# A change to a kernel

A Trainium2 kernel in raw Bass. Each change is traced through the code before it is run; then its result is given, and at the end why.

## The inputs

From the reference program:

~~~python
kernel_name = 'mk_vit_tower_d4_tok_img512_r4_fbfe20'
~~~

The reference program's inputs, by name, type and shape:

~~~text
x: float32 [64, 3, 96, 96]
L0_tok_w: float32 [128, 768]
L0_tok_b: float32 [128]
L0_attn_w_qkv: float32 [384, 128]
L0_attn_w_proj: float32 [128, 128]
L0_attn_b_proj: float32 [128]
L0_attn_ln_gamma: float32 [128]
L0_attn_ln_beta: float32 [128]
L0_ffn_rw: float32 [7, 128]
L0_ffn_rb: float32 [7]
L0_ffn_w1: float32 [8, 128, 512]
L0_ffn_b1: float32 [8, 512]
L0_ffn_w2: float32 [8, 512, 128]
L0_ffn_b2: float32 [8, 128]
L1_attn_W_in: float32 [128, 772]
L1_attn_conv_w: float32 [512, 4]
L1_attn_conv_b: float32 [512]
L1_attn_dt_bias: float32 [4]
L1_attn_A_log: float32 [4]
L1_attn_D_skip: float32 [4]
L1_attn_gnorm_w: float32 [256]
L1_attn_W_out: float32 [256, 128]
L1_attn_n1_g: float32 [128]
L1_attn_n1_b: float32 [128]
L1_attn_ffn_w1: float32 [128, 512]
L1_attn_ffn_b1: float32 [512]
L1_attn_ffn_w2: float32 [512, 128]
L1_attn_ffn_b2: float32 [128]
L1_attn_n3_g: float32 [128]
L1_attn_n3_b: float32 [128]
L1_ffn_Wr: float32 [128, 8]
L1_ffn_br: float32 [8]
L1_ffn_W1: float32 [8, 128, 512]
L1_ffn_b1: float32 [8, 512]
L1_ffn_W2: float32 [8, 512, 128]
L1_ffn_b2: float32 [8, 128]
L2_attn_WQ: float32 [8, 128, 64]
L2_attn_WV: float32 [8, 128, 64]
L2_attn_WU: float32 [512, 128]
L2_ffn_Wg: float32 [128, 8]
L2_ffn_W1: float32 [8, 128, 256]
L2_ffn_b1: float32 [8, 256]
L2_ffn_W2: float32 [8, 256, 128]
L2_ffn_b2: float32 [8, 128]
L3_attn_wq: float32 [8, 64, 16]
L3_attn_wk: float32 [8, 64, 16]
L3_attn_wv: float32 [8, 64, 16]
L3_attn_wo: float32 [128, 512]
L3_attn_gamma: float32 [128]
L3_attn_beta: float32 [128]
L3_ffn_r_w1: float32 [128, 32]
L3_ffn_r_b1: float32 [32]
L3_ffn_r_w2: float32 [32, 3]
L3_ffn_r_b2: float32 [3]
L3_ffn_wq0: float32 [128, 128]
L3_ffn_wk0: float32 [128, 128]
L3_ffn_wv0: float32 [128, 128]
L3_ffn_wo0: float32 [128, 128]
L3_ffn_wq1: float32 [128, 128]
L3_ffn_wk1: float32 [128, 64]
L3_ffn_wv1: float32 [128, 64]
L3_ffn_wo1: float32 [128, 128]
L3_ffn_wq2: float32 [128, 128]
L3_ffn_wk2: float32 [128, 16]
L3_ffn_wv2: float32 [128, 16]
L3_ffn_wo2: float32 [128, 128]
~~~

## The kernel

This version passes the check below. Parts that the changes do not touch are left out, as marked.

~~~python
from contextlib import ExitStack, contextmanager
import numpy as np
import concourse.bass as bass
from concourse import mybir
F32 = mybir.dt.float32
BF16 = mybir.dt.bfloat16
F32R = mybir.dt.float32r
ALU = mybir.AluOpType
ACT = mybir.ActivationFunctionType
AX = mybir.AxisListType.X
BATCH = 64
S = 36
D = 128
# ... lines 14 to 16 left out
P = TB * S
G = -(-BATCH // TB)
# ... lines 19 to 23 left out
NT = BATCH * S // 128
# ... lines 25 to 27 left out
def steps(eng, step, depth, count=G):
# ... lines 29 to 46 left out
class Weights:
    def __init__(self, wv, scale, wqk=None, wo=None, fold=None):
        self.wqk, self.wv, self.wo, self.scale, self.fold = wqk, wv, wo, scale, fold
# ... lines 50 to 73 left out
def patch_phase(nc, m, io):
    with ExitStack() as ctx:
        sem = ctx.enter_context(semaphores(nc, m, "tok"))
# ... lines 77 to 96 left out
        def _(pe):
# ... lines 98 to 110 left out
            def turn(n):
                c, k = CHUNKS[n]
                pe.wait_ge(biased, n + 1)
                at_least(pe, h_ready, n - 1)
                for g in range(k):
                    mm = pe.transpose(m.bank[2 + n % 2][0:P, g * D:(g + 1) * D],
                                      hT[:, n % 2, g * P:(g + 1) * P], m.ident[:, :])
                mm.then_inc(turned, 1)
# ... lines 119 to 124 left out
        def _(act):
# ... lines 126 to 132 left out
            for n, (c, k) in enumerate(CHUNKS):
                act.wait_ge(proj_psum, n + 1)
                at_least(act, turned, n - 1)
                act.activation(hT[:, n % 2, 0:k * P], m.bank[n % 2][:, 0:k * P], ACT.Identity,
                               bias=m.col("tok_b")).then_inc(biased, 1)
# ... lines 138 to 146 left out
class Taps:
    def __init__(self, nc, m, ctx, io):
        self.m, self.io = m, io
        self.win = ctx.enter_context(nc.sbuf_tensor("ss_win", [128, 6 * 128], F32))
        self.wtp = ctx.enter_context(nc.sbuf_tensor("ss_wtp", [128, 2, TAPS, 512], F32R))
        self.raw = m.YT[:, 0:TAPS * 512].rearrange("p (t n) -> p t n", t=TAPS)
    def begin(self, sem):
        self.loaded, self.steps, self.made = sem("taps_loaded"), sem("taps_steps"), sem("taps_made")
# ... lines 155 to 159 left out
    def scalar(self, act):
        pass
    def piece(self, pool, k):
        pool.wait_ge(self.loaded, 32)
        one = self.m.one.broadcast_to([128, 512])
        if k < TAPS:
# ... lines 166 to 168 left out
            pool.wait_ge(self.steps, 2 * k + 2)
            pool.tensor_tensor(self.wtp[:, 1, k, :], self.raw[:, k, :], self.wtp[:, 0, k, :], ALU.subtract).then_inc(self.made, 1)
class Fold:
    def __init__(self, nc, m, ctx, io):
        self.m, self.io = m, io
        self.wqk = ctx.enter_context(nc.sbuf_tensor("a2_wqk", [128, 1, 512], F32))
        self.wo = ctx.enter_context(nc.sbuf_tensor("a2_wo", [128, D], F32))
        self.f_in = m.YT[:, 0:128 + 256 + 256 + 4 * 128 + 4 * 128]
# ... lines 177 to 188 left out
    def scalar(self, act):
        act.wait_ge(self.psum, 1)
        act.activation(self.wqk[:, 0, 256:512], self.m.bank[0][:, 0:256], ACT.Copy).then_inc(self.copied, 1)
        act.wait_ge(self.psum, 2)
        act.activation(self.wo[:, :], self.m.bank[1][:, 0:D], ACT.Copy).then_inc(self.copied, 1)
    def piece(self, pool, k):
        if k == 0:
# ... lines 196 to 203 stand in the diff
        self.m, self.bias, self.func, self.experts, self.chunks, self.lead = m, bias, func, experts, chunks, lead
        self.w, self.b1, self.b2, self.router = (io[f"{name}_w1"], io[f"{name}_w2"]), io[f"{name}_b1a"], io[f"{name}_b2t"], io[f"{name}_router"]
        self.nb = len(BLOCKS)
        self.last = experts * self.nb
        self.ring = (lead + 1) * chunks
# ... lines 209 to 212 left out
        self.xt_psum, self.x_high, self.x_split = sem("xt_psum"), sem("x_high"), sem("x_split")
        self.lg_psum, self.lg_part, self.lg_ready = sem("lg_psum"), sem("lg_part"), sem("lg_ready")
        self.hid_psum, self.hid_full, self.hid_high, self.hid_low = sem("hid_psum"), sem("hid_full"), sem("hid_high"), sem("hid_low")
        self.y_psum, self.y_used, self.summed = sem("y_psum"), sem("y_used"), sem("summed")
        self.gs_ready, self.gt_psum, self.gt_ready, self.g_stored = sem("gs_ready"), sem("gt_psum"), sem("gt_ready"), sem("g_stored")
        self.g_loaded, self.lazied = [sem(f"g_loaded{k}") for k in range(4)], sem("lazied")
        self.back_psum, self.h_done = sem("back_psum"), sem("h_done")
        n = chunks * 128
# ... lines 221 to 234 left out
        self.gates_first, self.gates_middle, self.gates_last = gates(m, sem, sb)
# ... lines 236 to 292 left out
    def split(self, pool, e, k):
        high, low = self.wp[k][:, e % 2, 0, :], self.wp[k][:, e % 2, 1, :]
# ... lines 295 to 297 left out
    def stats(self, dve, g):
        dve.bn_stats(self.x_bn[:, g, :], self.m.H[:, g * D:(g + 1) * D])
        dve.drain()
        dve.bn_aggr(self.x_mv[:, g, :], self.x_bn[:, g, :]).then_inc(self.x_stats, 1)
    def normalise(self, pool, g):
# ... lines 303 to 308 left out
        pool.tensor_scalar(self.m.XN[:, g * D:(g + 1) * D], self.m.H[:, g * D:(g + 1) * D], self.x_mv[:, g, 0:1], r,
                           ALU.subtract, ALU.mult).then_inc(self.xn_ready, 1)
    def turn(self, pe, g, psum):
        pe.wait_ge(self.xn_ready, g + 1)
        pe.transpose(psum, self.m.XN[:, g * D:(g + 1) * D], self.m.ident[0:P, 0:P]).then_inc(self.xt_psum, 1)
    def high(self, act, g, psum, turned):
        act.wait_ge(self.xt_psum, turned)
        act.activation(self.xp[:, 0, g * P:(g + 1) * P], psum, ACT.Copy).then_inc(self.x_high, 1)
    def low(self, dve, g, psum, copied):
        dve.wait_ge(self.x_high, copied)
        dve.tensor_tensor(self.xp[:, 1, g * P:(g + 1) * P], psum, self.xp[:, 0, g * P:(g + 1) * P], ALU.subtract).then_inc(self.x_split, 1)
    def tiles_of(self, groups):
        return min(NT, groups * P // 128)
    def route(self, pe, first, end, psum, base):
        if first == end:
            return
        pe.wait_ge(self.r_split, 1)
        pe.wait_ge(self.x_split, self.groups_in(end))
        for t in range(first, end):
            out = psum[:, (t - base) * 16:(t - base + 1) * 16]
            pe.matmul(out, self.xp[:, 0, t * 128:(t + 1) * 128], self.wrp[:, :, :].rearrange("p a e -> p (a e)"), start=True, stop=False,
                      skip_group_check=True)
# ... lines 331 to 343 stand in the diff
                mm = pe.matmul(self.m.quad_bank[:, q % 4, 0:w], self.wp[0][:, e % 2, a, c * 128:(c + 1) * 128],
                               self.xp[:, b, t0:t0 + w], start=((a, b) == PARTS[0]), stop=((a, b) == PARTS[-1]))
            mm.then_inc(self.hid_psum, 1)
    def down(self, pe, i):
# ... lines 348 to 351 left out
        for c in range(self.chunks):
            q = i * self.chunks + c
# ... lines 354 to 357 left out
        for c in range(self.chunks):
            q = i * self.chunks + c
# ... lines 360 to 362 left out
        mm.then_inc(self.y_psum, 1)
    def gelu(self, act, i, c):
        e, n, t0, w = self.block(i)
        q = i * self.chunks + c
        if q == 0:
            act.wait_ge(self.b_loaded, 32)
        act.wait_ge(self.hid_psum, q + 1)
        at_least(act, self.hid_low, q - 3)
        act.activation(self.full[:, q % 4, 0:w], self.m.quad_bank[:, q % 4, 0:w], self.func,
                       bias=self.b1s[:, e * self.chunks + c:e * self.chunks + c + 1]).then_inc(self.hid_full, 1)
    def gelu_high(self, act, i, c):
        e, n, t0, w = self.block(i)
        q = i * self.chunks + c
        act.wait_ge(self.hid_full, q + 1)
        at_least(act, self.y_psum, i - self.lead)
        act.activation(self.hi[:, q % self.ring, 0:w], self.full[:, q % 4, 0:w], ACT.Copy).then_inc(self.hid_high, 1)
    def hidden(self, act, i):
        for c in range(self.chunks):
            self.gelu(act, i, c)
# ... lines 382 to 390 stand in the diff
            dve.tensor_tensor(self.lo[:, q % self.ring, 0:w], self.full[:, q % 4, 0:w], self.hi[:, q % self.ring, 0:w],
                              ALU.subtract).then_inc(self.hid_low, 1)
    def raw(self, dve, n):
# ... lines 394 to 396 left out
        dve.wait_ge(self.y_psum, n + 1)
        dve.tensor_scalar(self.sums[:, t0:t0 + w], self.y_bank(n)[:, 0:w], self.b2s[:, 0:1], None, ALU.add).then_inc(self.y_used, 1)
    def take_gates(self, eng, e, n):
        k = self.gate_at(e, n)
        eng.wait_ge(self.g_loaded[k % 4], 16 * (k // 4 + 1))
# ... lines 402 to 408 left out
    def gated(self, dve, i):
        e, n, t0, w = self.block(i)
        k = self.take_gates(dve, e, n)
        dve.wait_ge(self.y_psum, i + 1)
# ... lines 413 to 425 left out
    def logits(self, dve, psum, first, end, part):
        dve.wait_ge(self.lg_psum, end)
        lg = self.m.LG[:, first * 8:end * 8].rearrange("p (g e) -> p g e", e=8)
        both = psum[:, 0:(end - first) * 16].rearrange("p (g a e) -> p g a e", a=2, e=8)
        dve.tensor_tensor(lg, both[:, :, 0, :], self.bias.unsqueeze(1).broadcast_to([128, end - first, 8]), ALU.add).then_inc(self.lg_part, 1)
        dve.wait_ge(self.lg_part, part)
        dve.tensor_tensor(lg, lg, both[:, :, 1, :], ALU.add).then_inc(self.lg_ready, 1)
    def gpsimd(self, pool):
        for e in range(1, self.experts):
# ... lines 435 to 438 left out
            if self.aside is not None and e > 2:
                self.aside.piece(pool, e - 3)
    def tensor(self, pe, ups, downs):
        m, nb = self.m, self.nb
        def turn_gates():
            pe.wait_ge(self.gs_ready, 1)
            for k in range(2):
                mm = pe.transpose(m.bank[1][0:4 * NT, k * 128:(k + 1) * 128], self.gs[:, 4 * k:4 * k + 4, :].rearrange("p e t -> p (e t)"), m.ident[:, :])
            mm.then_inc(self.gt_psum, 1)
        def back(j):
            c, k = CHUNKS[j]
            pe.wait_ge(self.summed, self.last - 2 * nb + min(nb, -(-(c + k) * P // 512)))
            at_least(pe, self.h_done, j - 1)
            for g in range(k):
                tokens = min(P, NT * 128 - (c + g) * P)
                mm = pe.transpose(m.bank[j % 2][0:tokens, g * D:(g + 1) * D], self.sums[:, (c + g) * P:(c + g) * P + tokens], m.ident[:, :])
            mm.then_inc(self.back_psum, 1)
        for i in range(downs, self.last):
# ... lines 457 to 463 stand in the diff
                self.aside.tensor(pe)
            if i > self.last - nb:
                back(i - (self.last - nb) - 1)
        for j in range(nb - 1, len(CHUNKS)):
            keep_busy(pe, m, m.quad_bank[:, 0, :], 1)
            back(j)
# ... lines 470 to 481 stand in the diff
            dve.wait_ge(self.back_psum, j + 1)
            full = k if (c + k) * P <= NT * 128 else k - 1
            h = m.H[:, c * D:(c + full) * D]
            ins = dve.tensor_tensor(h, h, m.bank[j % 2][0:P, 0:full * D], ALU.add)
            if full < k:
                rows = NT * 128 - (c + full) * P
# ... lines 488 to 504 stand in the diff
            self.gated(dve, i)
            if i > nb and e < self.experts - 1:
                self.add(dve, i - 1)
            if e == self.experts - 1:
# ... lines 509 to 515 left out
        dve.wait_ge(self.h_done, len(CHUNKS))
def attention_phase(nc, m, name, w, hd=HD, ending="add", early=None, follow=None, channel_stats=None):
# ... lines 518 to 522 left out
    rounds = 2 * tiles // 4
    head_at = [n % tiles * heads_tile + n // tiles for n in range(NH)]
    post_norm = ending == "post_norm"
# ... lines 526 to 534 stand in the diff
        w_loaded = sem("w_loaded")
        stat_chain = sem("stat_chain")
        var_eps = sem("var_eps")
# ... lines 538 to 548 left out
        exps = sem("exps")
# ... lines 550 to 554 left out
        o_done = sem("o_done")
        y_psum = sem("y_psum")
        y_done = sem("y_done")
# ... lines 558 to 561 left out
        wo = sb("wo", [128, D]) if not w.fold else w.fold.wo
# ... lines 563 to 578 left out
        oT = sb("oT", [128, P])
# ... lines 580 to 583 left out
        if post_norm:
            xres_ready = sem("xres_ready")
            post_stats = sem("post_stats")
            post_eps = sem("post_eps")
            post_rstd = sem("post_rstd")
            post_normed = sem("post_normed")
            post_scaled = sem("post_scaled")
            h_done = sem("h_done")
            yt = sb("yt", [P, 2, D])
            bnb = sb("bnb", [P, 2, 6])
            mvb = sb("mvb", [P, 2, 2])
            veb = sb("veb", [P, 2, 1])
            rstdb = sb("rstdb", [P, 2, 1])
        xbank, obank, ptbank, sbank = m.bank[0], m.bank[2], m.bank[3], m.quad_bank
        qkbank = [m.bank[1], m.quad_bank[:, 2, :]][0:rounds]
        o_at, z_at = obank[:, 0:P], obank[:, P:2 * P]
        scores = sbank[0:P, 0:heads_tile, 0:tiles * P].rearrange("p b (s j) -> p b s j", s=tiles)
# ... lines 601 to 606 stand in the diff
        @block.sync
        def _(sp):
            if not w.fold:
                sp.dma_start(wqk[:, :, :], w.wqk).then_inc(w_loaded, 16)
                sp.dma_start(wo[:, :], w.wo).then_inc(w_loaded, 16)
# ... lines 612 to 618 left out
        def _(pool):
            def step(t, par):
# ... lines 621 to 629 left out
                if post_norm and live(t, 1):
                    g = t - 1
                    pool.wait_ge(xn_ready, g + 1)
                    pool.tensor_tensor(m.XN[:, bass.ts(g, D)], xn[:, q, :], m.row("a0_b_proj"), ALU.add).then_inc(xres_ready, 1)
                if post_norm and live(t, 6):
                    g = t - 6
                    pool.wait_ge(post_normed, g + 1)
                    pool.tensor_tensor(yt[:, par, :], yt[:, par, :], m.row("a0_gamma"), ALU.mult).then_inc(post_scaled, 1)
                    pool.wait_ge(post_scaled, g * 2 + 1)
                    pool.tensor_tensor(yt[:, par, :], yt[:, par, :], m.row("a0_beta"), ALU.add).then_inc(post_scaled, 1)
                    pool.wait_ge(post_scaled, g * 2 + 2)
                    h = m.H[:, bass.ts(g, D)]
                    pool.tensor_tensor(h, h, yt[:, par, :], ALU.add).then_inc(h_done, 1)
                if post_norm and live(t, 5):
                    g = t - 5
                    pool.wait_ge(post_stats, g * 2 + 2)
                    pool.tensor_tensor(veb[:, q, :], mvb[:, q, 1:2], m.eps[0:P, :], ALU.add).then_inc(post_eps, 1)
                    pool.wait_ge(post_eps, g + 1)
                    pool.tensor_tensor(rstdb[:, q, :], veb[:, q, :], m.mhalf[0:P, :], ALU.pow).then_inc(post_rstd, 1)
                if mix is not None:
                    if t == 1:
                        mix.split_router(pool)
                    if t == 2:
                        mix.split_up(pool, 0)
                    if t == 3:
# ... lines 655 to 661 stand in the diff
        @block.tensor
        def _(pe):
            if marked:
# ... lines 665 to 671 left out
            def probabilities(g, q, half):
                pe.wait_ge(exps, g * 2 + (half + 1))
# ... lines 674 to 687 left out
            def scores_half(g, q, half):
                pe.wait_ge(qk_ready, g * rounds + rounds)
                at_least(pe, exps, g * 2 + (half - 1))
                banks = range(heads_tile // 2 * half, heads_tile // 2 * (half + 1))
                if mix is not None and half:
                    mix.route(pe, routed_by(g + 2), routed_by(g + 3), lg_at, 0)
# ... lines 694 to 702 left out
            def step(t, par):
                q = 1 - par
                if live(t, 3):
# ... lines 706 to 713 stand in the diff
                    pe.wait_ge(xn_ready, g + 1)
                    at_least(pe, v_ready, g - 1)
                    pe.transpose(xbank[:, 0:P], xn[:, par, :], m.ident[0:P, 0:P]).then_inc(xt_psum, 1)
# ... lines 717 to 724 left out
                if live(t, 5):
                    g = t - 5
                    pe.wait_ge(o_done, g + 1)
# ... lines 728 to 733 left out
                    if ending == "channels":
                        pe.matmul(xbank[:, 0:P], wo[:, :], oT[:, :], start=True, stop=True).then_inc(y_psum, 1)
                    else:
                        pe.matmul(xbank[0:P, 0:D], oT[:, :], wo[:, :], start=True, stop=True).then_inc(y_psum, 1)
# ... lines 738 to 742 left out
                if live(t, 3):
                    g = t - 3
                    if live(t, 5):
                        pe.wait_ge(y_done, g - 1)
# ... lines 747 to 750 left out
                    for tile in range(tiles if w.wv is None and not w.fold else 0):
                        mm = pe.transpose(xbank[0:P, tile * 128:(tile + 1) * 128], qk[:, q, tiles + tile, :], m.ident[:, :])
                    if w.wv is not None:
                        mm = pe.matmul(xbank[0:P, 0:NH * hd], xT[:, q, :], wv[:, 0, :], start=True, stop=True)
# ... lines 755 to 759 left out
                if live(t, 4):
                    g = t - 4
                    at_least(pe, o_done, g)
# ... lines 763 to 766 left out
                    for s in range(2):
                        for j in range(NH // 2):
# ... lines 769 to 794 stand in the diff
            act.wait_ge(pads_set, 1)
            def turned(g, par, half):
# ... lines 797 to 800 left out
            def exponentials(g, q, half):
# ... lines 802 to 804 left out
                for n in range(4 * half, 4 * half + 4):
                    e = act.activation(E[:, q, n, :], scores[:, n // tiles, n % tiles, :], ACT.Exp, scale=w.scale,
                                       bias=shift[:, q, n:n + 1], accum_out=total[:, q, n:n + 1])
                e.then_inc(exps, 1)
# ... lines 809 to 815 left out
            def step(t, par):
                q = 1 - par
                if live(t, 2):
# ... lines 819 to 821 left out
                    act.activation(xT[:, par, :], xbank[:, 0:P], ACT.Copy).then_inc(xt_ready, 1)
                for i, g in enumerate(turned_in(t)):
                    mix.high(act, g, turn_at(i), turned_by(t))
# ... lines 825 to 832 left out
                if live(t, 3):
# ... lines 834 to 836 left out
                    act.activation(v[:, q, :, 0:4:3, :], xbank[0:P, 0:NH * hd].rearrange("p (j s c) -> p j s c", s=2, c=HD),
                                   ACT.Copy).then_inc(v_ready, 1)
                if live(t, 2) and rounds == 2:
# ... lines 840 to 855 stand in the diff
            dve.drain().then_inc(pads_set, 1)
            if marked:
# ... lines 858 to 860 left out
            def maxima(g, q, half):
# ... lines 862 to 868 left out
                at_least(dve, exps, (g - 1) * 2)
                dve.tensor_scalar(shift[:, q, 4 * half:4 * half + 4], top, -w.scale, None, ALU.mult).then_inc(shift_ready, 1)
            def step(t, par):
# ... lines 872 to 919 left out
                if live(t, 0):
# ... lines 921 to 923 left out
                    dve.bn_stats(bn6[:, par, :], m.H[:, bass.ts(g, D)]).then_inc(stat_chain, 1)
                    dve.drain()
                    dve.bn_aggr(mv[:, par, :], bn6[:, par, :]).then_inc(stat_chain, 1)
                if channel_stats is not None and live(t, 6):
                    dve.wait_ge(y_done, t - 5)
                    channel_stats(dve, t - 6)
                if mix is not None and t == G + 3:
                    mix.logits(dve, lg_at, 0, early_tiles, 1)
                if mix is not None and 0 <= t - 7 < G:
                    dve.wait_ge(h_done, t - 6)
                    mix.stats(dve, t - 7)
                if post_norm and live(t, 5):
                    g = t - 5
                    dve.wait_ge(y_done, g + 1)
                    dve.bn_stats(bnb[:, q, :], yt[:, q, :]).then_inc(post_stats, 1)
                    dve.drain()
                    dve.bn_aggr(mvb[:, q, :], bnb[:, q, :]).then_inc(post_stats, 1)
                if live(t, 4):
                    g = t - 4
                    dve.wait_ge(o_psum, g + 1)
                    at_least(dve, o_done, g)
                    dve.tensor_copy(recT[:, :], z_at).then_inc(o_read, 1)
# ... lines 946 to 958 stand in the diff
    last = G + 3
    turned_in = lambda t: [t - 4] if 4 <= t < G else [G - 4, G - 3] if t == G else [t - 3] if t > G else []
    turned_by = lambda t: min(G, max(0, t - 3)) if t < G else t - 2
    W = QUAD * P
    with ExitStack() as ctx:
        sem = ctx.enter_context(semaphores(nc, m, name))
        sb = lambda s, shape, dt=F32: ctx.enter_context(nc.sbuf_tensor(f"{name}_{s}", shape, dt))
# ... lines 966 to 972 left out
        s_psum, shift_ready, exps, rec_ready, normed = sem("s_psum"), sem("shift_ready"), sem("exps"), sem("rec_ready"), sem("normed")
        pt_psum, pt_ready, v_psum, v_ready = sem("pt_psum"), sem("pt_ready"), sem("v_psum"), sem("v_ready")
        o_psum, o_done, y_psum, y_done = sem("o_psum"), sem("o_done"), sem("y_psum"), sem("y_done")
        wp = weights.parts
        wo = sb("wo", [128, tiles, D])
# ... lines 978 to 988 left out
        oT = sb("oT", [128, tiles * P])
        xbank, pbank, obank, ptbank, sbank = m.bank[0], m.bank[1], m.bank[2], m.bank[3], m.quad_bank
# ... lines 991 to 995 left out
        mix = follow(nc, m, ctx, lambda n: sem("f_" + n), late)
        turn_at = lambda i: xbank[:, (1 + i) * P:(2 + i) * P]
        lg_at = sbank[:, 3, 2 * P:512]
        routed_by = lambda t: mix.tiles_of(turned_by(t - 1))
        early_tiles = routed_by(G - 1)
# ... lines 1001 to 1330 left out
def tree_gates(m, sem, sb):
# ... lines 1332 to 1339 left out
    def last(dve):
# ... lines 1341 to 1344 left out
        for i in range(2):
            up = (left, right)[i][:, :, 0:1]
# ... lines 1347 to 1351 left out
def best_gates(m, sem, sb):
    own, own2, own3, exped, shifted = sem("gate_start"), sem("gate_chain"), sem("gate_best"), sem("gate_exped"), sem("gate_shifted")
    top, tot = sb("top", [128, NT]), sb("tot", [128, NT])
    pr, one, two, tmp = (sb(s, [128, NT, 8]) for s in ("pr", "one", "two", "tmp"))
# ... lines 1356 to 1379 left out
ES = 8
ROUTE = {}
for _name, _width in (("before", P), ("ones", 8 * G), ("full", NT), ("tile", 43), ("slot", 128), ("high", G), ("low", G), ("real", 1)):
    ROUTE[_name] = (sum(w for _, w in ROUTE.values()), _width)
ROUTE_WIDTH = sum(w for _, w in ROUTE.values())
class Sorted:
    def __init__(self, nc, m, ctx, tiles):
        sb = lambda s, shape, dt=F32: ctx.enter_context(nc.sbuf_tensor("f1_" + s, shape, dt))
        self.m, self.tiles, self.ring = m, tiles, 6
        self.rows = nc.dram_tensor("f1_y_rows", (tiles * 128, D), F32).ap()
        self.slot, self.gate = sb("slot_of", [P, G], mybir.dt.uint32), sb("gate", [P, G])
        self.y = m.T
        self.stored = [m.kept.enter_context(nc.semaphore(f"f1_stored{b}")) for b in range(self.ring)]
# ... lines 1393 to 1412 left out
    def __init__(self, nc, ctx, io):
        self.io = io
        self.raw = ctx.enter_context(nc.sbuf_tensor("a1_wqk", [128, 1, 8 * 128], F32))
        self.parts = ctx.enter_context(nc.sbuf_tensor("a1_wp", [128, 2, 8 * 128], F32R))
    def begin(self, sem):
        self.loaded, self.high, self.split = sem("a1_w_loaded"), sem("a1_w_high"), sem("a1_w_split")
    def sync(self, sp):
        sp.dma_start(self.raw[:, :, :], self.io["a1_wqk"]).then_inc(self.loaded, 16)
    def scalar(self, act):
        act.wait_ge(self.loaded, 16)
        act.activation(self.parts[:, 0, :], self.raw[:, 0, :], ACT.Copy).then_inc(self.high, 1)
# ... lines 1424 to 1430 left out
def sorted_experts_phase(nc, m, name, io, func, chunks, stored, x_rows, result, aside):
# ... lines 1432 to 1434 left out
    EG = ES * G
# ... lines 1436 to 1438 left out
        sem = ctx.enter_context(semaphores(nc, m, name))
        sb = lambda s, shape, dt=F32: ctx.enter_context(nc.sbuf_tensor(f"{name}_{s}", shape, dt))
# ... lines 1441 to 1448 left out
        y_psum, y_done = sem("y_psum"), sem("y_done")
# ... lines 1450 to 1458 left out
        one = sb("one", [P, ES, G])
        run, spot = sb("run", [P, EG]), sb("spot", [P, ES, G])
# ... lines 1461 to 1521 left out
            def turn(j):
                pe.wait_ge(gathered[j % XB], 16 * (j // XB + 1))
                at_least(pe, xt_ready, j - 1)
                pe.transpose(m.bank[2 + j % 2][:, 0:128], xs[:, j % XB, :], m.ident[:, :]).then_inc(xt_psum, 1)
            def up(j):
                pe.wait_ge(xt_ready, j + 1)
                pe.wait_ge(staged, j + 1)
                for h in range(halves):
                    at_least(pe, hid_ready, j * halves + h - 3)
                    for c in range(2):
                        n = (2 * h + c) * 128
                        mm = pe.matmul(m.quad_bank[:, (j * halves + h) % 4, c * 128:(c + 1) * 128], w1t[:, j % 3, n:n + 128],
                                       xT[:, j % 2, :], start=True, stop=True)
                    mm.then_inc(hid_psum, 1)
            def down(j):
                pe.wait_ge(hid_ready, (j + 1) * halves)
                at_least(pe, y_done, j - 1)
                for c in range(chunks):
                    mm = pe.matmul(m.bank[j % 2][:, 0:D], hid[:, j % 2, c * 128:(c + 1) * 128], w2t[:, j % 3, c * 128:(c + 1) * 128],
                                   start=(c == 0), stop=(c == chunks - 1))
                mm.then_inc(y_psum, 1)
# ... lines 1543 to 1665 left out
        sb = lambda s, shape, dt=F32: ctx.enter_context(nc.sbuf_tensor(f"fs_{s}", shape, dt))
        self.m, self.io, self.rows, self.layer = m, io, rows, layer
        self.nb, hid_n = len(CHUNKS), 4 * 128
        self.steps = self.nb + 4
# ... lines 1670 to 1672 left out
        self.hid_psum, self.hid_ready, self.y_psum, self.t_sum = sem("fs_hid_psum"), sem("fs_hid_ready"), sem("fs_y_psum"), sem("fs_t_sum")
# ... lines 1674 to 1677 left out
        self.lg_psum, self.lg_ready = sem("fs_lg_psum"), sem("fs_lg_ready")
# ... lines 1679 to 1692 left out
        io = self.io
# ... lines 1694 to 1726 left out
    def up(self, pe, n):
        m, layer = self.m, self.layer
        c0, k = CHUNKS[n]
        pe.wait_ge(layer.t_split, c0 + k)
        if n == 0:
            pe.wait_ge(self.w_split, 1)
            pe.wait_ge(layer.cv_ready, 4 * self.nb)
            pe.wait_ge(layer.xc_ready, G)
            pe.wait_ge(layer.decay, G)
        for c in range(4):
            i = n * 4 + c
            at_least(pe, self.hid_ready, i - 2)
            for a, b in PARTS:
                mm = pe.matmul(self.hid_bank(i)[:, 0:k * P], self.w1p[:, a, c * 128:(c + 1) * 128],
                               m.XP[:, b, c0 * P:(c0 + k) * P], start=((a, b) == PARTS[0]), stop=((a, b) == PARTS[-1]))
            mm.then_inc(self.hid_psum, 1)
    def down(self, pe, n):
        layer = self.layer
        c0, k = CHUNKS[n]
        pe.wait_ge(self.hid_ready, (n + 1) * 4)
        if n == 0:
            pe.wait_ge(self.loaded, 48)
            pe.wait_ge(layer.z_ready, G)
        if n == 1:
            pe.wait_ge(layer.ys_ready, G)
        at_least(pe, self.t_sum, n - 1)
        for g in range(k):
            for c in range(4):
                mm = pe.matmul(self.y_bank(n)[0:P, g * D:(g + 1) * D], self.hid[:, n % 2, c, g * P:(g + 1) * P],
                               self.w2s[:, c * 128:(c + 1) * 128], start=(c == 0), stop=(c == 3))
        mm.then_inc(self.y_psum, 1)
    def turn(self, pe, n):
        m = self.m
        c, k = CHUNKS[n]
        pe.wait_ge(self.xn_ready, n + 1)
        if n == 0:
            pe.wait_ge(self.layer.yt_ready, G)
        at_least(pe, self.xt_ready, n)
        for g in range(k):
            mm = pe.transpose(self.turn_bank[:, g * P:(g + 1) * P], m.XN[:, (c + g) * D:(c + g + 1) * D], m.ident[0:P, 0:P])
        mm.then_inc(self.xt_psum, 1)
    def route(self, pe, n):
        m = self.m
        c, k = CHUNKS[n]
        pe.wait_ge(self.xt_ready, n + 1)
        if n == 0:
            pe.wait_ge(self.layer.sum_ready, G)
        for g in range(c, c + k):
            mm = pe.matmul(self.lg_bank[0:P, g * 8:(g + 1) * 8], m.XT[:, g * P:(g + 1) * P], self.wr[:, :], start=True, stop=True)
        mm.then_inc(self.lg_psum, 1)
# ... lines 1777 to 1848 left out
    def logits(self, dve):
        m = self.m
        dve.wait_ge(self.lg_psum, self.nb)
        dve.tensor_tensor(m.LG[0:P, 0:G * 8].rearrange("p (g e) -> p g e", e=8), self.lg_bank[0:P, 0:G * 8].rearrange("p (g e) -> p g e", e=8),
                          m.small("br").unsqueeze(1).broadcast_to([P, G, 8]), ALU.add).then_inc(self.lg_ready, 1)
        dve.wait_ge(self.lg_ready, 1)
# ... lines 1855 to 1858 left out
        sem = ctx.enter_context(semaphores(nc, m, "ss"))
        sb = lambda s, shape, dt=F32: ctx.enter_context(nc.sbuf_tensor(f"ss_{s}", shape, dt))
# ... lines 1861 to 1863 left out
        lg_psum, lg_ready, absolute, exped, dt_chain = sem("lg_psum"), sem("lg_ready"), sem("absolute"), sem("exped"), sem("dt_chain")
# ... lines 1865 to 1870 left out
        masked, xdt_ready, mix_ready, y_psum = sem("masked"), sem("xdt_ready"), sem("mix_ready"), sem("y_psum")
# ... lines 1872 to 1874 left out
        stats, eps_added, rstd_ready = sem("stats"), sem("eps_added"), sem("rstd_ready")
        normed, scaled = sem("normed"), sem("scaled")
# ... lines 1877 to 1901 left out
        yt, tt = sb("yt", [P, 2, D]), sb("tt", [P, 2, D])
# ... lines 1903 to 1912 left out
        layer.xn_ready, layer.scaled = xn_ready, scaled
# ... lines 1914 to 1930 left out
            def high(s):
                x, hi, _, k = xp_views(s)
                pool.wait_ge(xt_ready, s + 1)
                pool.tensor_tensor(hi, x, m.one.unsqueeze(2).broadcast_to([128, k * TB, S]), ALU.mult).then_inc(xp_high, 1)
            def low(s):
                x, hi, lo, _ = xp_views(s)
                pool.wait_ge(xp_high, s + 1)
                pool.tensor_tensor(lo, x, hi, ALU.subtract).then_inc(xp_ready, 1)
# ... lines 1939 to 1986 left out
            def route(n):
                c, k = CHUNKS[n]
                pe.wait_ge(xt_ready, n + 1)
                for g in range(c, c + k):
                    mm = pe.matmul(t_bank[0:P, g * 8:(g + 1) * 8], m.XT[:, g * P:(g + 1) * P], wr[:, :], start=True, stop=True)
                return mm
# ... lines 1993 to 2005 left out
            def turn(n):
                c, k = CHUNKS[n]
                pe.wait_ge(xn_ready, n + 1)
                at_least(pe, xt_ready, n - 1)
                for g in range(k):
                    mm = pe.transpose(m.bank[n % 2][:, g * P:(g + 1) * P], m.XN[:, (c + g) * D:(c + g + 1) * D], m.ident[0:P, 0:P])
                mm.then_inc(xt_psum, 1)
# ... lines 2013 to 2267 left out
    def __init__(self, nc, m, ctx):
        real = BATCH * S
        self.parts = -(-real // 512)
        while real % self.parts:
            self.parts += 1
        self.part, self.m = real // self.parts, m
        self.bn6 = ctx.enter_context(nc.sbuf_tensor("bn_bn6", [128, self.parts, 6], F32))
# ... lines 2275 to 2278 left out
SETS = 3
# ... lines 2280 to 2285 left out
def routes_phase(nc, m, channels, raw_rows, rows):
    B = G * TB
    with ExitStack() as ctx:
        sem = ctx.enter_context(semaphores(nc, m, "rt", m.kept))
# ... lines 2290 to 2293 left out
        sb = lambda s, shape: ctx.enter_context(nc.sbuf_tensor(f"rt_{s}", shape, F32))
# ... lines 2295 to 2307 left out
        lg, pr, one, tmp = (sb(n, [B, 1, SETS]) for n in ("lg", "pr", "one", "tmp"))
# ... lines 2309 to 2449 left out
def routed_attention_phase(nc, m, name, io, rows, stored, out):
# ... lines 2451 to 2454 left out
    depth = 4
    with ExitStack() as ctx:
        sem = ctx.enter_context(semaphores(nc, m, name))
        sb = lambda s, shape, dt=F32: ctx.enter_context(nc.sbuf_tensor(f"{name}_{s}", shape, dt))
# ... lines 2459 to 2468 left out
        s_psum, max_ready, shift_ready, exps = sem("s_psum"), sem("max_ready"), sem("shift_ready"), sem("exps")
        pt_psum, pt_ready = sem("pt_psum"), sem("pt_ready")
        rec_ready, recs_ready = sem("rec_ready"), sem("recs_ready")
        o_psum, o_read, o_done = sem("o_psum"), sem("o_read"), sem("o_done")
        y_psum, y_done = sem("y_psum"), sem("y_done")
# ... lines 2474 to 2476 left out
        wo = sb("wo", [128, 2, D])
# ... lines 2478 to 2490 left out
        oT = sb("oT", [128, P])
        marks = sb("marks", [128, 4 * P])
        xbank, qkbank, obank, ptbank, sbank = m.bank[0], m.bank[1], m.bank[2], m.bank[3], m.quad_bank
# ... lines 2494 to 2540 left out
        def _(pe):
# ... lines 2542 to 2560 left out
            def step(t, par):
# ... lines 2562 to 2618 left out
        def _(act):
# ... lines 2620 to 2625 left out
            def exponentials(g, u, half):
# ... lines 2627 to 2629 left out
                for n in range(4 * half, 4 * half + 4):
                    e = act.activation(E[:, u, n, :], scores[:, n // tiles, n % tiles, :], ACT.Exp, scale=scale,
                                       bias=shift[:, u, n:n + 1], accum_out=total[:, u, n:n + 1])
                e.then_inc(exps, 1)
            def step(t, par):
# ... lines 2635 to 2654 left out
        def _(dve):
# ... lines 2656 to 2669 left out
            def step(t, par):
# ... lines 2671 to 2707 left out
def build(nc, io, out):
    with ExitStack() as ctx:
# ... lines 2710 to 2712 left out
        m.bank = [ctx.enter_context(nc.psum_tensor(f"bank{b}", [128, 512], F32)) for b in range(4)]
        m.quad_bank = ctx.enter_context(nc.psum_tensor("quad_bank", [128, 4, 512], F32))
# ... lines 2715 to 2717 left out
        m.rows = ctx.enter_context(nc.sbuf_tensor("rows", list(io["rows"].shape), F32))
        m.bconst = ctx.enter_context(nc.sbuf_tensor("bconst", list(io["bconst"].shape), BF16))
        m.XN = ctx.enter_context(nc.sbuf_tensor("XN", [P, G * D], F32))
        m.row = lambda n, p=P: m.rows[0:p, ROWS.index(n) * D:(ROWS.index(n) + 1) * D]
        m.small = lambda n, w=8, p=P: m.row("small", p)[:, SMALL[n]:SMALL[n] + w]
# ... lines 2723 to 2732 left out
        m.one = m.const[:, 131 + 2 * P:132 + 2 * P]
# ... lines 2734 to 2741 left out
        m.rw = ctx.enter_context(nc.sbuf_tensor("rw", list(io["rt_w"].shape), F32))
        m.rw_loaded = ctx.enter_context(nc.semaphore("rw_loaded"))
# ... lines 2744 to 2749 left out
        m.image_rows = m.bconst[:, 9 * P:9 * P + 128]
        m.col = lambda n: m.cols[:, COLS.index(n):COLS.index(n) + 1]
        patch_phase(nc, m, io)
# ... lines 2753 to 2759 stand in the diff
        with ExitStack() as early:
            fold = Fold(nc, m, early, io)
            f2 = lambda nc, m, ctx, sem, room: Mixture(nc, m, ctx, sem, "f2", io, m.small("none", p=128), ACT.Gelu_apprx_tanh, 8, 2, best_gates, room, 2, fold)
            with ExitStack() as between:
                weights, result = WideWeights(nc, between, io), Sorted(nc, m, between, SORTED_TILES)
                sorted_experts_phase(nc, m, "f1", io, ACT.Gelu, 4, stored, x_rows, result, weights)
                wide_attention_phase(nc, m, "a1", io, weights, result, f2)
            attention_phase(nc, m, "a2", Weights(None, 64 ** -0.5, fold=fold), ending="channels",
                            channel_stats=channels.add, early=lambda sp: sp.dma_start(m.rw[:, :], io["rt_w"]).then_inc(m.rw_loaded, 16))
        rows = nc.dram_tensor("a3_rows", (G * P, 2 * D), F32).ap()
# ... lines 2770 to 2777 left out
def laid_out(a):
# ... lines 2779 to 2801 left out
    small = np.zeros(D, f)
# ... lines 2803 to 2915 left out
~~~

## The check

Each version is built for the chip and then run in the instruction-level simulator with its race detector on. The run must end, and the outputs must be finite and agree with the reference within bounds. A version can fail by a data race, a semaphore race, a deadlock, NaN or inf, wrong values, a read of memory that it has not written, or a refusal by the build. The simulator fills memory that was never written with NaN and refuses most reads of bytes that still belong to an earlier tile.

## Change 1, to the kernel above

~~~diff
--- before.py
+++ after.py
@@ -196,8 +196,8 @@
             pool.wait_ge(self.copied, 1)
             pool.tensor_tensor(self.wqk[:, 0, 256:512], self.wqk[:, 0, 256:512], self.f_in[:, 384:640], ALU.mult).then_inc(self.made, 1)
 class Mixture:
-    def __init__(self, nc, m, ctx, sem, name, io, bias, func, experts, chunks, gates, room, lead, aside=None):
-        self.aside = aside
+    def __init__(self, nc, m, ctx, sem, name, io, bias, func, experts, chunks, gates, room, lead, aside=None, gates_at=0):
+        self.aside, self.gates_at, self.turn_at = aside, gates_at, 1 + lead + gates_at // 2
         if aside is not None:
             aside.begin(sem)
         sb = lambda s, shape, dt=F32: ctx.enter_context(nc.sbuf_tensor(f"{name}_{s}", shape, dt))
@@ -331,13 +331,13 @@
             mm = pe.matmul(out[:, 0:8], self.xp[:, 1, t * 128:(t + 1) * 128], self.wrp[:, 0, :], start=False, stop=True,
                            skip_group_check=True)
         mm.then_inc(self.lg_psum, end - first)
-    def up(self, pe, i):
+    def up(self, pe, i, chunks=None):
         e, n, t0, w = self.block(i)
         if n == 0:
             pe.wait_ge(self.w_split[0], e + 1)
         if e == 0:
             pe.wait_ge(self.x_split, self.groups_in((t0 + w) // 128))
-        for c in range(self.chunks):
+        for c in chunks or range(self.chunks):
             q = i * self.chunks + c
             at_least(pe, self.hid_full, q - 3)
             for a, b in PARTS:
@@ -382,9 +382,9 @@
             if c:
                 self.gelu_high(act, i, c - 1)
         self.gelu_high(act, i, self.chunks - 1)
-    def lows(self, dve, i):
+    def lows(self, dve, i, chunks=None):
         e, n, t0, w = self.block(i)
-        for c in range(self.chunks):
+        for c in chunks or range(self.chunks):
             q = i * self.chunks + c
             dve.wait_ge(self.hid_high, q + 1)
             at_least(dve, self.y_psum, i - self.lead)
@@ -457,7 +457,7 @@
             if ups <= i + self.lead < self.last:
                 self.up(pe, i + self.lead)
             self.down(pe, i)
-            if i == 1 + self.lead:
+            if i == self.turn_at:
                 turn_gates()
             if i == nb and self.aside is not None:
                 pe.wait_ge(self.gt_ready, 1)
@@ -470,12 +470,12 @@
     def scalar(self, act, done):
         for i in range(done, self.last):
             self.hidden(act, i)
-            if i == 1 + 2 * self.lead:
+            if i == self.turn_at + self.lead:
                 act.wait_ge(self.gt_psum, 1)
                 act.activation(self.gT[:, :, :].rearrange("p a k -> p (a k)"), self.m.bank[1][0:4 * NT, 0:256], ACT.Copy).then_inc(self.gt_ready, 1)
             if i == self.nb + self.lead and self.aside is not None:
                 self.aside.scalar(act)
-    def vector(self, dve, done):
+    def vector(self, dve, done, between={}):
         m, nb = self.m, self.nb
         def finish(j):
             c, k = CHUNKS[j]
@@ -488,17 +488,21 @@
                 h = m.H[0:rows, (c + full) * D:(c + k) * D]
                 ins = dve.tensor_tensor(h, h, m.bank[j % 2][0:rows, full * D:k * D], ALU.add)
             ins.then_inc(self.h_done, 1)
-        dve.wait_ge(self.lg_ready, 2)
-        self.gates_first(dve)
         for i in range(self.last):
             e, n = divmod(i, nb)
+            if i in between:
+                between[i]()
+            if i == self.gates_at:
+                dve.wait_ge(self.lg_ready, 2)
+                self.gates_first(dve)
             if done <= i + self.lead < self.last:
                 self.lows(dve, i + self.lead)
             if e == 0:
                 self.raw(dve, n)
-                if n < len(self.gates_last):
-                    self.gates_last[n](dve)
-                if n == len(self.gates_last) - 1:
+                k = n - self.gates_at
+                if 0 <= k < len(self.gates_last):
+                    self.gates_last[k](dve)
+                if k == len(self.gates_last) - 1:
                     dve.drain()
                     dve.tensor_copy(self.gs[:, :, :].rearrange("p e t -> p t e"), m.GATE[:, :].rearrange("p (t e) -> p t e", e=8)).then_inc(self.gs_ready, 1)
                 continue
@@ -526,9 +530,10 @@
     depth = 7 if post_norm else 6
     marked = spare and not post_norm
     joined = lambda eng, step, depth: [step(t, t % 2) for t in range(G + 8)]
-    run = joined if follow is not None or channel_stats is not None else steps
-    turned_in = lambda t: [] if follow is None or t < 9 else [t - 9] if t < G + 5 else [G - 4, G - 3] if t == G + 5 else [t - 8]
-    turned_by = lambda t: max(0, t - 8) if t < G + 5 else t - 7
+    to_last_value = lambda eng, step, depth: [step(t, t % 2) for t in range(G + 4)]
+    run = to_last_value if follow is not None else joined if channel_stats is not None else steps
+    turned_in = lambda t: [] if follow is None or t < 9 else [t - 9]
+    turned_by = lambda t: max(0, t - 8)
     with ExitStack() as ctx:
         sem = ctx.enter_context(semaphores(nc, m, name))
         sb = lambda s, shape, dt=F32: ctx.enter_context(nc.sbuf_tensor(f"{name}_{s}", shape, dt))
@@ -601,6 +606,7 @@
         mix = follow(nc, m, ctx, lambda n: sem("f_" + n), late) if follow is not None else None
         turn_at = lambda i: xbank[:, (1 + i) * P:(2 + i) * P]
         lg_at = m.quad_bank[:, 3, tiles * P:512]
+        first_gelu = sb("first_gelu", [128, 1]) if follow is not None else None
         routed_by = lambda t: mix.tiles_of(turned_by(t - 1))
         early_tiles = routed_by(G + 2) if follow is not None else None
         block = ctx.enter_context(nc.Block())
@@ -655,7 +661,7 @@
                         mix.split_down(pool, 0)
                     if 0 <= t - 7 < G:
                         mix.normalise(pool, t - 7)
-            run(pool, step, depth)
+            (joined if mix is not None else run)(pool, step, depth)
             if mix is not None:
                 mix.gpsimd(pool)
             clear_spent(pool, m)
@@ -706,8 +712,6 @@
                     scores_half(t - 3, q, 0)
                 for i, g in enumerate(turned_in(t)):
                     pe.wait_ge(v_ready, min(G, t - 3))
-                    if t > G + 3:
-                        pe.wait_ge(y_done, min(G, t - 5))
                     mix.turn(pe, g, turn_at(i))
                 if live(t, 2):
                     g = t - 2
@@ -769,26 +773,32 @@
                             mm = pe.matmul(o_at[SLOT * j:SLOT * (j + 1), :], v[:, par, j, 2 * s:2 * s + 2, :].rearrange("p a c -> p (a c)"),
                                            pT[:, par, head_at.index(2 * j + s), :], start=(s == 0), stop=(s == 1), skip_group_check=True)
                     mm.then_inc(o_psum, 1)
-                if mix is not None:
-                    after_step(t)
-            def after_step(t):
-                if t == G + 3:
-                    pe.wait_ge(exps, 2 * G)
-                    pe.wait_ge(mix.lg_ready, 1)
-                    mix.up(pe, 0)
-                if t == G + 4:
-                    mix.up(pe, 1)
-                if t == G + 5:
-                    mix.route(pe, early_tiles, 14, qkbank[0], early_tiles)
-                    mix.down(pe, 0)
-                if t == G + 6:
-                    mix.route(pe, 14, 16, qkbank[0], early_tiles)
-                    mix.up(pe, 2)
-                if t == G + 7:
-                    mix.route(pe, 16, NT, qkbank[0], early_tiles)
-                    mix.down(pe, 1)
+            def last_groups():
+                pe.wait_ge(exps, 2 * G)
+                mix.up(pe, 0, (0, 1))
+                mix.turn(pe, G - 5, turn_at(1))
+                pe.wait_ge(o_done, G)
+                pe.wait_ge(y_done, G - 1)
+                pe.wait_ge(mix.x_split, G - 5)
+                pe.matmul(xbank[0:P, 0:D], oT[:, :], wo[:, :], start=True, stop=True).then_inc(y_psum, 1)
+                pe.wait_ge(mix.lg_ready, 1)
+                mix.up(pe, 0, (2, 3))
+                mix.up(pe, 1, (0, 1))
+                mix.turn(pe, G - 4, turn_at(2))
+                mix.up(pe, 1, (2, 3))
+                mix.down(pe, 0)
+                pe.wait_ge(mix.x_split, G - 4)
+                mix.turn(pe, G - 3, turn_at(1))
+                mix.up(pe, 2)
+                pe.wait_ge(mix.x_split, G - 3)
+                mix.turn(pe, G - 2, turn_at(2))
+                pe.wait_ge(y_done, G)
+                mix.turn(pe, G - 1, turn_at(0))
+                mix.down(pe, 1)
+                mix.route(pe, early_tiles, NT, qkbank[0], early_tiles)
             run(pe, step, depth)
             if mix is not None:
+                last_groups()
                 mix.tensor(pe, 3, 2)
         @block.scalar
         def _(act):
@@ -840,16 +850,33 @@
                     queries_keys(t - 2, par, 1)
                 if live(t, 3):
                     exponentials(t - 3, q, 1)
-                for c in range(mix.chunks if mix is not None else 0):
-                    if t in (G + 3, G + 5):
-                        mix.gelu(act, (t - G - 3) // 2, c)
-                    if t in (G + 4, G + 6):
-                        mix.gelu_high(act, (t - G - 4) // 2, c)
+            def last_groups():
+                act.activation(first_gelu[:, :], m.one, mix.func)
+                mix.gelu(act, 0, 0)
+                mix.gelu(act, 0, 1)
+                mix.high(act, G - 5, turn_at(1), G - 4)
+                mix.gelu(act, 0, 2)
+                mix.gelu(act, 0, 3)
+                for c in range(4):
+                    mix.gelu_high(act, 0, c)
+                mix.high(act, G - 4, turn_at(2), G - 3)
+                for c in range(4):
+                    mix.gelu(act, 1, c)
+                mix.high(act, G - 3, turn_at(1), G - 2)
+                for c in range(4):
+                    mix.gelu_high(act, 1, c)
+                for c in range(4):
+                    mix.gelu(act, 2, c)
+                mix.high(act, G - 2, turn_at(2), G - 1)
+                mix.high(act, G - 1, turn_at(0), G)
+                for c in range(4):
+                    mix.gelu_high(act, 2, c)
+                mix.hidden(act, 3)
             run(act, step, depth)
             if mix is not None:
-                mix.hidden(act, 2)
+                last_groups()
                 mix.gates_middle(act, mix.lg_ready)
-                mix.scalar(act, 3)
+                mix.scalar(act, 4)
         @block.vector
         def _(dve):
             dve.memset(v[:, :, :, 1:3, :].rearrange("p u j a c -> p (u j) (a c)"), 0.0)
@@ -946,13 +973,43 @@
                     dve.wait_ge(o_read, g + 1)
                     at_least(dve, y_psum, g)
                     dve.tensor_tensor(oT[:, :], o_at, recT[:, :], ALU.mult).then_inc(o_done, 1)
-                if mix is not None and t in (G + 4, G + 6):
-                    mix.lows(dve, (t - G - 4) // 2)
+            def stats_of(g):
+                dve.wait_ge(h_done, g + 1)
+                mix.stats(dve, g)
+            def scaled(g):
+                dve.wait_ge(post_rstd, g + 1)
+                dve.tensor_scalar(yt[:, g % 2, :], yt[:, g % 2, :], mvb[:, g % 2, 0:1], rstdb[:, g % 2, :],
+                                  ALU.subtract, ALU.mult).then_inc(post_normed, 1)
+            def last_groups():
+                g = G - 1
+                dve.wait_ge(y_psum, G)
+                dve.wait_ge(xres_ready, G)
+                dve.wait_ge(h_done, g - 1)
+                dve.tensor_tensor(yt[:, g % 2, :], m.XN[:, bass.ts(g, D)], xbank[0:P, 0:D], ALU.add).then_inc(y_done, 1)
+                mix.low(dve, G - 5, turn_at(1), G - 4)
+                dve.wait_ge(y_done, G)
+                dve.bn_stats(bnb[:, g % 2, :], yt[:, g % 2, :]).then_inc(post_stats, 1)
+                dve.drain()
+                dve.bn_aggr(mvb[:, g % 2, :], bnb[:, g % 2, :]).then_inc(post_stats, 1)
+                scaled(G - 2)
+                stats_of(G - 3)
+                mix.lows(dve, 0, (0, 1))
+                scaled(G - 1)
+                mix.lows(dve, 0, (2, 3))
+                stats_of(G - 2)
+                mix.low(dve, G - 4, turn_at(2), G - 3)
+                stats_of(G - 1)
+                mix.lows(dve, 1)
+                mix.low(dve, G - 3, turn_at(1), G - 2)
+            def last_turned():
+                mix.low(dve, G - 2, turn_at(2), G - 1)
+                mix.low(dve, G - 1, turn_at(0), G)
             run(dve, step, depth)
-            dve.wait_ge(y_done, G)
             if mix is not None:
-                mix.logits(dve, qkbank[0], early_tiles, NT, 2)
-                mix.vector(dve, 2)
+                last_groups()
+                mix.vector(dve, 2, {1: last_turned, 2: lambda: mix.logits(dve, qkbank[0], early_tiles, NT, 2)})
+            else:
+                dve.wait_ge(y_done, G)
 def wide_attention_phase(nc, m, name, io, weights, arriving, follow):
     hd, tiles, nb = 64, 4, len(CHUNKS)
     scale = hd ** -0.5
@@ -2753,7 +2810,7 @@
         with ExitStack() as early:
             taps = Taps(nc, m, early, io)
             w = Weights(io["a0_wv"], HD ** -0.5, io["a0_wqk"], io["a0_wo"])
-            f0 = lambda nc, m, ctx, sem, room: Mixture(nc, m, ctx, sem, "f0", io, m.small("rb0", p=128), ACT.Gelu, 8, 4, tree_gates, room, 1, taps)
+            f0 = lambda nc, m, ctx, sem, room: Mixture(nc, m, ctx, sem, "f0", io, m.small("rb0", p=128), ACT.Gelu, 8, 4, tree_gates, room, 1, taps, 2)
             attention_phase(nc, m, "a0", w, ending="post_norm", follow=f0)
             x_rows = nc.dram_tensor("f1_x_rows", (G * P, D), F32).ap()
             stored = state_phase(nc, m, io, taps, x_rows)
~~~

### Trace

1. The hunks, in order.
- `Mixture.__init__`: adds `gates_at` and `turn_at = 1 + lead + gates_at // 2`.
- `up`, `lows`: optional `chunks` subset.
- `tensor`, `scalar`: `turn_gates` and the `gT` copy (bank[1], `gt_psum`, `gt_ready`) keyed on `turn_at`.
- `vector`: `between` hooks; the `lg_ready` wait, `gates_first` and `gates_last` shift by `gates_at`.
- `run`: with `follow`, G + 4 steps; `turned_in` and `turned_by` simplified.
- New SBUF tensor `first_gelu` [128, 1].
- Pool keeps G + 8 steps.
- PE: the `y_done` wait before `turn` goes; `after_step` becomes `last_groups`.
- ACT and DVE: new `last_groups`; DVE also `last_turned` and the late `logits`.
- `f0` gets `gates_at` 2.

2. Numbers. NT = 64·36/128 = 18. The definition of TB is left out; P = TB·36 ≤ 128 and `turn_at(2)` ending at 3P ≤ 512 fit TB = 3, P = 108, G = 22, used from here on. Blocks of 512 tokens give nb = 5. For f0: lead 1, chunks 4, ring 8, `turn_at` 3. For f2: `turn_at` = 3 and `turn_at + lead` = 5 = 1 + 2·2, so f2's schedule is the old one, with `lg_ready` waited at i = 0.

3. What the short run drops. t runs to 25. Groups turned in the loop: t − 9 = 0..16, so `xt_psum`, `x_high`, `x_split` end at 17. PE's y matmul at t = 25 is g = 20, so `y_psum` = 21; `last_groups` adds g = 21. DVE `post_stats` reach g = 20, the new block adds g = 21. `mix.stats` at t − 7 reaches 18; `stats_of` adds 19, 20, 21. The DVE line that increments `post_normed` in the loop is left out; pool consumes g = t − 6 and the new block supplies `scaled(20)`, `scaled(21)`, which matches a loop ending at g = 19. The removed wait `y_done` under `t > G + 3` could no longer fire.

4. Bank[0]: columns 0:128 hold y, `turn_at(0)` = 108:216 overlaps them, `turn_at(1)` = 216:324, `turn_at(2)` = 324:432. The Trainium skill, "PSUM — Partial Sum Buffer", says two engines in one bank and quadrant at once collide even on disjoint columns, so every access to the bank needs an order, not only overlapping ones.

5. First new access: `mix.turn(pe, G - 5, turn_at(1))`, group 17. Its waits: `exps` ≥ 44, those inside `up(0, (0, 1))`, and `xn_ready` ≥ 18. Who may be in bank[0]? From steps t = 25: ACT `high` and DVE `low` of group 16 at 108:216, and DVE's read of y(20). In PE's step 25 the y matmul of g = 20 follows the turn of group 16; the waits between them (lines 728 to 733) are left out. The o matmul of g = 21 waits `at_least(pe, o_done, g)`, which covers DVE step 24 only. `x_split` in `up(0)` is `groups_in(4)`, about 5. `xn_ready` ≥ 18 comes from pool step 24.

6. Does anything then order turn(17) after DVE's read of y(20)? The wait `pe.wait_ge(y_done, G - 1)` stands after the transpose, not before. The old code waited `y_done` ≥ min(G, t − 5) = 21 before turning group 17 at t = 26; that wait went with the hunk, which corrects step 3: the turn it guarded moved and lost it. `exps` ≥ 44 is ACT's second half of g = 21 at t = 24. It needs `shift_ready` from DVE's `maxima` of step 24 or thereabouts, whereas y(20) is only produced in PE step 25. PE therefore issues: y matmul g = 20 (t = 25), o matmuls g = 21, six matmuls of `up(0, (0, 1))`-size work, then the transpose into 216:324. DVE reads `xbank[0:P, 0:D]` after `y_psum` ≥ 21 and increments `y_done` to 21. No printed PE wait between these names `y_done`: the one in the step sits under `live(t, 3)`, false at t = 25 since g would be 22. The bytes are disjoint (0:128 against 216:324), the bank and quadrants 0 to 3 are shared. The pair is unordered on the printed lines; lines 763 to 766 are left out.

7. The y matmul of g = 21 waits `o_done` 22, `y_done` 21, `x_split` 17 (group 16 read). ACT's `high(G - 5, turn_at(1), G - 4)` waits only `xt_psum` ≥ 18 and reads bank[0] at 216:324. PE's matmul into 0:128 does not wait `x_high` 18, and ACT does not wait `y_psum` 22. DVE's add reading 0:128 waits `y_psum`, `xres_ready`, `h_done`, none implying `x_high` 18; `low` waits for it only afterwards. So ACT's read of turn(17) is unordered against both a PE write and a DVE read of the same bank. All lines of these three blocks are printed, apart from lines of `down`, which come later.

8. `turn(G - 4, turn_at(2))` waits `xn_ready` 19 and, earlier, `lg_ready` 1 and `hid_full` up to 2 through `up(1, (0, 1))`. `hid_full` 3 would follow `high(17)` in ACT's queue; 2 does not. DVE's `low(17)` and the y(21) read are not waited for either: `x_split` ≥ 18 is waited only after `down(0)`. A further same-bank pair. By byte range these all stay apart: reuse of 216:324 waits `x_split` 18, reuse of 324:432 waits 19, and `turn_at(0)` waits `y_done` 22.

9. Deadlock? turn(19) needs `xn_ready` 20, from pool t = 26, which needs `stats_of(19)`, `h_done` 20 from `post_normed` 20 of the loop, and pool's own earlier wait on `post_normed` 21 from `scaled(20)`, which needs `post_rstd` 21 from pool t = 25. These chain forward. DVE's `low(17)` needs `high(17)`, reached after two gelus. `mix.hidden(act, 3)` precedes `gates_middle`; `up(3)` is at i = 2 of `tensor`, after `route`, and `lows(3)` follows `gates_first` at i = 2. `turn_gates` at i = 3 waits `gs_ready`, set at n = 2 + len(`gates_last`) − 1; that length is left out, so this cycle cannot be settled.

10. `first_gelu`: reads `m.one`, a constant column pool already reads, and is never read itself. Four bytes of growth. Bank[1]: late logits are read at DVE i = 2, before `gs_ready`, which gates `turn_gates`.

11. Weighing. Byte ranges are ordered and no printed cycle appears. The old code placed waits so that turns into bank[0] followed the y reads, and the new block drops them: the earliest exposed pair is turn(17) against the read of y(20), resting partly on left-out lines; the pair in step 7 is fully printed and unordered on every schedule. A bank conflict on bank[0] is the forecast, a data race; it would pass only if conflicts are judged by bytes or by actual overlap in time.

Verdict before the run: it fails with a data race (chance of passing: 35 in 100).

### Result

The version failed with a data race.

~~~text
PsumBankConflict: PSUM bank conflict (core 0): Activation READ(bank0) and the earlier PE WRITE(bank0) both use PSUM bank 0, partitions 0-31, and nothing orders them: the earlier instruction is PE instruction #857 and engine Activation is only synchronized with PE instructions through #856.
Prior Instruction I-2289 :  PE Matmult wait:S[a0_f_x_split]>=17 out=[dt.float32@bank0_set:[[512, 108], [1, 128]]] in=[dt.float32@a0_wo_set:[[128, 128], [1, 128]], dt.float32@a0_oT_set:[[108, 128], [1, 108]]] start_tensor_calc=True stop_tensor_calc=True tile_size=(128, 128) tile_position=(0, 0)  update:S[a0_y_psum]++1
Current Instruction I-4508 : ACT Activation wait:S[a0_f_xt_psum]>=18 out=[dt.float32r@XP_set+1836:[[4752, 128], [1, 108]]] in=[dt.float32@bank0_set+216:[[512, 128], [1, 108]], 0, 1, 0] func=ActivationFunctionType.Copy  update:S[a0_f_x_high]++1
~~~

## Trying a fix

Step 7 found this: PE #857 is the y matmul that waits `a0_f_x_split` 17, the ACT read is `high` at `xt_psum` 18, with no `x_high` wait between. Steps 5, 6 and 8 name sister pairs; the later turns and the paired last reads need the same order.

~~~diff
--- before.py
+++ after.py
@@ -777,21 +777,23 @@
                 pe.wait_ge(exps, 2 * G)
                 mix.up(pe, 0, (0, 1))
+                pe.wait_ge(y_done, G - 1)
+                pe.wait_ge(mix.x_split, G - 5)
                 mix.turn(pe, G - 5, turn_at(1))
                 pe.wait_ge(o_done, G)
-                pe.wait_ge(y_done, G - 1)
-                pe.wait_ge(mix.x_split, G - 5)
+                pe.wait_ge(mix.x_high, G - 4)
                 pe.matmul(xbank[0:P, 0:D], oT[:, :], wo[:, :], start=True, stop=True).then_inc(y_psum, 1)
                 pe.wait_ge(mix.lg_ready, 1)
                 mix.up(pe, 0, (2, 3))
                 mix.up(pe, 1, (0, 1))
+                pe.wait_ge(y_done, G)
+                pe.wait_ge(mix.x_split, G - 4)
                 mix.turn(pe, G - 4, turn_at(2))
                 mix.up(pe, 1, (2, 3))
                 mix.down(pe, 0)
-                pe.wait_ge(mix.x_split, G - 4)
+                pe.wait_ge(mix.x_split, G - 3)
                 mix.turn(pe, G - 3, turn_at(1))
                 mix.up(pe, 2)
-                pe.wait_ge(mix.x_split, G - 3)
+                pe.wait_ge(mix.x_split, G - 2)
                 mix.turn(pe, G - 2, turn_at(2))
-                pe.wait_ge(y_done, G)
                 mix.turn(pe, G - 1, turn_at(0))
                 mix.down(pe, 1)
@@ -868,5 +870,5 @@
                 for c in range(4):
                     mix.gelu(act, 2, c)
-                mix.high(act, G - 2, turn_at(2), G - 1)
+                mix.high(act, G - 2, turn_at(2), G)
                 mix.high(act, G - 1, turn_at(0), G)
                 for c in range(4):
@@ -1003,5 +1005,5 @@
                 mix.low(dve, G - 3, turn_at(1), G - 2)
             def last_turned():
-                mix.low(dve, G - 2, turn_at(2), G - 1)
+                mix.low(dve, G - 2, turn_at(2), G)
                 mix.low(dve, G - 1, turn_at(0), G)
             run(dve, step, depth)
~~~

Each PE write to bank[0] in `last_groups` now follows every earlier ACT and DVE read there, and the last two transposes are read only once both are written, first by ACT, then by DVE. The new risk is a cycle: `x_split` 19 and 20 need `low(18)` and `low(19)`, whose printed predecessors need only PE work issued earlier. The left-out length of `gates_last` and the waits in `down` could still hide a deadlock, which keeps some doubt. Chance of passing: 80 in 100.

The patched version passed the check.

The run confirms that bank 0 is now ordered and that the added waits close no cycle; it was not run on a chip. The patch cures the fault. It gives up overlap: `turn(18)` waits for DVE's `low(17)`, and `high(20)` waits for the last transpose. No run tested a hunk alone. The two waits moved before `turn(17)` are likely surplus, as is `y_done` beside `x_split` on the DVE queue.

## Why change 1 failed

The rule that decides is in the message and in the Trainium skill, "PSUM — Partial Sum Buffer": two engines need an order per bank and quadrant, not per address, so disjoint columns do not help. By that page an overlap on a chip raises `PSUM_COLLISION` and can corrupt the read (not run). Before the change, waits on `y_done` guarded the late turns; those before the y matmul, other than `o_done`, are left out.

The trace in hindsight. Step 7 decided it. Step 11 is false where it calls turn(17) against the read of y(20) the earliest exposed pair: the reported matmul waits `y_done` 21, so both had run before it without a message. They are likely ordered by unprinted waits. Step 11 also says too broadly that the new block drops the waits on the y reads: `y_done` 22 still stood before `turn(21)`. Step 2 is false where it ends `turn_at(2)` at 3P: the slice is 3P to 4P, 324:432, as step 4 has it, and it still fits in 512.

The guess P = 108, G = 22 in step 2 is confirmed (17·108 = 1836, 2·22·108 = 4752). nb = 5, the "six matmuls" of step 6 and the `post_normed` count of step 3 rested on left-out lines. The result shows that same-bank pairs are judged by ordering, not bytes. The patched version, which leaves `turn_gates` unchanged, ran to the end, which settles step 9's open cycle in the simulator.

To carry over. When a pipelined loop's tail is unrolled by hand and results share a PSUM bank at different columns, list each engine's accesses to that bank. For every two accesses by different engines that share a quadrant of that bank, two reads included, check that one is ordered after the other. A PE write may wait for the readers of the earlier results, or a reader may wait until the later write is done, as `high(20)` does in the patch.
